# Moving start-up and top-key work off the critical engines in a gated cross-attention and expert-retrieval kernel: iota placement, query/key step order, and the top-index conversion

A Trainium2 kernel in raw Bass, reviewed for correctness before it was run.

## The reference

~~~python
import numpy as np
import jax
import jax.numpy as jnp
def _softmax(x, axis=-1):
    return jax.nn.softmax(x, axis=axis)
def _gelu(x):
    return jax.nn.gelu(x, approximate=True)
def _silu(x):
    return jax.nn.silu(x)
def _sigmoid(x):
    return jax.nn.sigmoid(x)
def _layernorm(x, axis=-1, eps=1e-05):
    m = jnp.mean(x, axis=axis, keepdims=True)
    v = jnp.var(x, axis=axis, keepdims=True)
    return (x - m) / jnp.sqrt(v + eps)
def _scatter_add(tgt, idx, src, axis=0):
    return tgt.at[idx].add(src)
def _segment_sum(src, seg, n):
    return jax.ops.segment_sum(src, seg, n)
kernel_name = 'mk_flamingo_gated_d1_seqx_r8_929586'
def setup_inputs(seed: int=0):
    np.random.seed(seed)
    _w = jnp.asarray
    def _rec_inputs():
        import jax
        import jax.numpy as jnp
        _rk = jax.random.key(seed)
        x = 7.22e-05 + 1 * jax.random.normal(jax.random.fold_in(_rk, 1), (8, 128, 256), jnp.float32)
        _lenS = 128 - jax.random.randint(jax.random.fold_in(_rk, 7), (8,), 0, max(1, 128 // 4) + 1, jnp.int32)
        _lenS2 = 128 - jax.random.randint(jax.random.fold_in(_rk, 8), (8,), 0, max(1, 128 // 4) + 1, jnp.int32)
        _ctx_1024P = jax.random.normal(jax.random.fold_in(_rk, 11), (8, 16, 128), jnp.float32)
        _ctx_1024c = jax.random.dirichlet(jax.random.fold_in(_rk, 511), 0.3 * jnp.ones((16,), jnp.float32), (8, 128))
        _ctx_1024t = jnp.einsum('bsk,bkd->bsd', _ctx_1024c, _ctx_1024P)
        _ctx_1024t = _ctx_1024t * jax.lax.rsqrt(jnp.mean(jnp.square(_ctx_1024t)) + 1e-12) * 0.953939
        ctx_1024 = -0.000673644 + 1.00013 * (_ctx_1024t + 0.3 * jax.random.normal(jax.random.fold_in(_rk, 611), (8, 128, 128), jnp.float32))
        _g = jax.random.normal(jax.random.fold_in(_rk, 9001), (2, 1), jnp.float32)
        _g = jnp.sign(_g) * jnp.maximum(jnp.abs(_g), 1.0) + (_g == 0) * 1.0
        g_xattn = _g[0]
        g_ffn = _g[1]
        return (x, ctx_1024, g_xattn, g_ffn)
    x, ctx_1024, g_xattn, g_ffn = _rec_inputs()
    def _L0_xattn_setup():
        import jax, jax.numpy as jnp
        import numpy as np
        B, S1, S2, DCA = (2, 256, 128, 16)
        QDIM, KDIM, H = (256, 128, 16)
        HD = QDIM // H
        SCALE = HD ** (-0.5)
        EPS = 1e-06
        DCA_WEIGHT = 1.0
        def _ln(t, w, b):
            m = jnp.mean(t, axis=-1, keepdims=True)
            v = jnp.var(t, axis=-1, keepdims=True)
            return (t - m) * jax.lax.rsqrt(v + EPS) * w + b
        def _attn(q, k, v):
            s = jnp.einsum('bhqd,bhkd->bhqk', q, k) * SCALE
            p = jax.nn.softmax(s, axis=-1)
            return jnp.einsum('bhqk,bhkd->bhqd', p, v)
        key = jax.random.key(seed)
        ks = jax.random.split(key, 8)
        w = lambda k, shape: jax.random.normal(k, shape, jnp.float32) * 0.02
        return {'x': jax.random.normal(ks[0], (B, S1, QDIM), jnp.float32), 'y': jax.random.normal(ks[1], (B, S2 + DCA, KDIM), jnp.float32), 'Wq': w(ks[2], (QDIM, QDIM)), 'bq': jnp.zeros((QDIM,), jnp.float32), 'Wk': w(ks[3], (KDIM, QDIM)), 'bk': jnp.zeros((QDIM,), jnp.float32), 'Wv': w(ks[4], (KDIM, QDIM)), 'bv': jnp.zeros((QDIM,), jnp.float32), 'Wkv_dca': w(ks[5], (KDIM, 2 * QDIM)), 'bkv_dca': jnp.zeros((2 * QDIM,), jnp.float32), 'qn_w': jnp.ones((HD,), jnp.float32), 'qn_b': jnp.zeros((HD,), jnp.float32), 'kn_w': jnp.ones((HD,), jnp.float32), 'kn_b': jnp.zeros((HD,), jnp.float32), 'kn_dca_w': jnp.ones((HD,), jnp.float32), 'kn_dca_b': jnp.zeros((HD,), jnp.float32), 'Wo': w(ks[6], (QDIM, QDIM)), 'bo': jnp.zeros((QDIM,), jnp.float32)}
    _L0_xattn_all = _L0_xattn_setup()
    _L0_xattn_in = {k: v for k, v in _L0_xattn_all.items() if k in ('Wq', 'bq', 'Wk', 'bk', 'Wv', 'bv', 'Wkv_dca', 'bkv_dca', 'qn_w', 'qn_b', 'kn_w', 'kn_b', 'kn_dca_w', 'kn_dca_b', 'Wo', 'bo')}
    del _L0_xattn_all
    def _L0_ffn_setup():
        import jax, jax.numpy as jnp
        import numpy as np
        from jax import lax
        D_MODEL = 256
        D_CROSS = 1024
        D_RETR = 128
        D_PRIV = 128
        N_EXPERTS = 2048
        N_HEADS = 8
        K_PER_HEAD = 8
        NUM_KEYS = int(np.sqrt(N_EXPERTS))
        BATCH, SEQ = (2, 256)
        key = jax.random.key(seed)
        ks = jax.random.split(key, 10)
        s = 0.02
        return {'hidden_states': jax.random.normal(ks[0], (BATCH, SEQ, D_MODEL), jnp.float32), 'W_up': jax.random.normal(ks[1], (D_CROSS, D_MODEL), jnp.float32) * s, 'b_up': jnp.zeros((D_CROSS,), jnp.float32), 'W_down': jax.random.normal(ks[2], (D_PRIV, D_CROSS), jnp.float32) * s, 'b_down': jnp.zeros((D_PRIV,), jnp.float32), 'W_q': jax.random.normal(ks[3], (D_RETR * N_HEADS, D_PRIV), jnp.float32) * s, 'keys': jax.random.normal(ks[4], (N_HEADS, NUM_KEYS, 2, D_RETR // 2), jnp.float32) * s, 'down_embed': jax.random.normal(ks[5], (N_EXPERTS, D_PRIV), jnp.float32) * s, 'up_embed': jax.random.normal(ks[6], (N_EXPERTS, D_MODEL), jnp.float32) * s}
    _L0_ffn_all = _L0_ffn_setup()
    _L0_ffn_in = {k: v for k, v in _L0_ffn_all.items() if k in ('W_up', 'b_up', 'W_down', 'b_down', 'W_q', 'keys', 'down_embed', 'up_embed')}
    del _L0_ffn_all
    return {'x': x, 'ctx_1024': ctx_1024, 'g_xattn': g_xattn, 'g_ffn': g_ffn, 'L0_xattn_Wq': _L0_xattn_in['Wq'], 'L0_xattn_bq': _L0_xattn_in['bq'], 'L0_xattn_Wk': _L0_xattn_in['Wk'], 'L0_xattn_bk': _L0_xattn_in['bk'], 'L0_xattn_Wv': _L0_xattn_in['Wv'], 'L0_xattn_bv': _L0_xattn_in['bv'], 'L0_xattn_Wkv_dca': _L0_xattn_in['Wkv_dca'], 'L0_xattn_bkv_dca': _L0_xattn_in['bkv_dca'], 'L0_xattn_qn_w': _L0_xattn_in['qn_w'], 'L0_xattn_qn_b': _L0_xattn_in['qn_b'], 'L0_xattn_kn_w': _L0_xattn_in['kn_w'], 'L0_xattn_kn_b': _L0_xattn_in['kn_b'], 'L0_xattn_kn_dca_w': _L0_xattn_in['kn_dca_w'], 'L0_xattn_kn_dca_b': _L0_xattn_in['kn_dca_b'], 'L0_xattn_Wo': _L0_xattn_in['Wo'], 'L0_xattn_bo': _L0_xattn_in['bo'], 'L0_ffn_W_up': _L0_ffn_in['W_up'], 'L0_ffn_b_up': _L0_ffn_in['b_up'], 'L0_ffn_W_down': _L0_ffn_in['W_down'], 'L0_ffn_b_down': _L0_ffn_in['b_down'], 'L0_ffn_W_q': _L0_ffn_in['W_q'], 'L0_ffn_keys': _L0_ffn_in['keys'], 'L0_ffn_down_embed': _L0_ffn_in['down_embed'], 'L0_ffn_up_embed': _L0_ffn_in['up_embed']}
def reference(x, ctx_1024, g_xattn, g_ffn, L0_xattn_Wq, L0_xattn_bq, L0_xattn_Wk, L0_xattn_bk, L0_xattn_Wv, L0_xattn_bv, L0_xattn_Wkv_dca, L0_xattn_bkv_dca, L0_xattn_qn_w, L0_xattn_qn_b, L0_xattn_kn_w, L0_xattn_kn_b, L0_xattn_kn_dca_w, L0_xattn_kn_dca_b, L0_xattn_Wo, L0_xattn_bo, L0_ffn_W_up, L0_ffn_b_up, L0_ffn_W_down, L0_ffn_b_down, L0_ffn_W_q, L0_ffn_keys, L0_ffn_down_embed, L0_ffn_up_embed):
    import jax
    import jax.numpy as jnp
    def _L0_xattn_ref(x, y, Wq, bq, Wk, bk, Wv, bv, Wkv_dca, bkv_dca, qn_w, qn_b, kn_w, kn_b, kn_dca_w, kn_dca_b, Wo, bo):
        import jax, jax.numpy as jnp
        import numpy as np
        B, S1, S2, DCA = (2, 256, 128, 16)
        QDIM, KDIM, H = (256, 128, 16)
        HD = QDIM // H
        SCALE = HD ** (-0.5)
        EPS = 1e-06
        DCA_WEIGHT = 1.0
        def _ln(t, w, b):
            m = jnp.mean(t, axis=-1, keepdims=True)
            v = jnp.var(t, axis=-1, keepdims=True)
            return (t - m) * jax.lax.rsqrt(v + EPS) * w + b
        def _attn(q, k, v):
            s = jnp.einsum('bhqd,bhkd->bhqk', q, k) * SCALE
            p = jax.nn.softmax(s, axis=-1)
            return jnp.einsum('bhqk,bhkd->bhqd', p, v)
        b, s1, _ = x.shape
        y_dca = y[:, -DCA:, :]
        y_main = y[:, :-DCA, :]
        kv_dca = (y_dca @ Wkv_dca + bkv_dca).reshape(b, DCA, 2, H, HD)
        k_dca = _ln(kv_dca[:, :, 0], kn_dca_w, kn_dca_b)
        v_dca = kv_dca[:, :, 1]
        s2 = y_main.shape[1]
        q = _ln((x @ Wq + bq).reshape(b, s1, H, HD), qn_w, qn_b)
        kv = jnp.concatenate([y_main @ Wk + bk, y_main @ Wv + bv], axis=-1)
        kv = kv.reshape(b, s2, H, 2 * HD)
        k = _ln(kv[..., :HD], kn_w, kn_b)
        v = kv[..., HD:]
        qT = q.transpose(0, 2, 1, 3)
        ctx = _attn(qT, k.transpose(0, 2, 1, 3), v.transpose(0, 2, 1, 3))
        ctx = ctx.transpose(0, 2, 1, 3).reshape(b, s1, QDIM)
        ctx_dca = _attn(qT, k_dca.transpose(0, 2, 1, 3), v_dca.transpose(0, 2, 1, 3))
        ctx_dca = ctx_dca.transpose(0, 2, 1, 3).reshape(b, s1, QDIM)
        ctx = ctx + DCA_WEIGHT * ctx_dca
        return ctx @ Wo + bo
    def _L0_ffn_ref(hidden_states, W_up, b_up, W_down, b_down, W_q, keys, down_embed, up_embed):
        import jax, jax.numpy as jnp
        import numpy as np
        from jax import lax
        D_MODEL = 256
        D_CROSS = 1024
        D_RETR = 128
        D_PRIV = 128
        N_EXPERTS = 2048
        N_HEADS = 8
        K_PER_HEAD = 8
        NUM_KEYS = int(np.sqrt(N_EXPERTS))
        BATCH, SEQ = (2, 256)
        b, t, _ = hidden_states.shape
        act = jax.nn.silu
        h = act(jnp.einsum('btd,cd->btc', hidden_states, W_up) + b_up)
        h = jnp.einsum('btc,pc->btp', h, W_down) + b_down
        q = jnp.einsum('btp,rp->btr', h, W_q)
        q = q.reshape(b, t, 2, N_HEADS, D_RETR // 2).transpose(2, 0, 1, 3, 4)
        sim = jnp.einsum('pbthn,hkpn->pbthk', q, keys)
        scores, idx = lax.top_k(sim, K_PER_HEAD)
        sx, sy = (scores[0], scores[1])
        ix, iy = (idx[0], idx[1])
        all_scores = (sx[..., :, None] + sy[..., None, :]).reshape(b, t, N_HEADS, K_PER_HEAD * K_PER_HEAD)
        all_indices = (ix[..., :, None] * NUM_KEYS + iy[..., None, :]).reshape(b, t, N_HEADS, K_PER_HEAD * K_PER_HEAD)
        sc, pk = lax.top_k(all_scores, K_PER_HEAD)
        indices = jnp.take_along_axis(all_indices, pk, axis=-1)
        de = down_embed[indices]
        ue = up_embed[indices]
        z = jnp.einsum('btd,bthkd->bthk', h, de)
        z = act(z * jax.nn.softmax(sc, axis=-1))
        out = jnp.einsum('bthk,bthkd->btd', z, ue)
        return out
    x = x + jnp.tanh(g_xattn[0]) * _L0_xattn_ref(_layernorm(x, axis=-1), ctx_1024, L0_xattn_Wq, L0_xattn_bq, L0_xattn_Wk, L0_xattn_bk, L0_xattn_Wv, L0_xattn_bv, L0_xattn_Wkv_dca, L0_xattn_bkv_dca, L0_xattn_qn_w, L0_xattn_qn_b, L0_xattn_kn_w, L0_xattn_kn_b, L0_xattn_kn_dca_w, L0_xattn_kn_dca_b, L0_xattn_Wo, L0_xattn_bo)
    x = x + jnp.tanh(g_ffn[0]) * _L0_ffn_ref(_layernorm(x, axis=-1), L0_ffn_W_up, L0_ffn_b_up, L0_ffn_W_down, L0_ffn_b_down, L0_ffn_W_q, L0_ffn_keys, L0_ffn_down_embed, L0_ffn_up_embed)
    return x
_drawn_inputs = setup_inputs
def setup_inputs(seed=0):
    import zlib
    import numpy as np
    out = dict(_drawn_inputs(seed))
    spreads = {'L0_xattn_bq': (0.0, 0.8),
     'L0_xattn_bk': (0.0, 0.527),
     'L0_xattn_bv': (0.0, 0.433),
     'L0_xattn_bkv_dca': (0.0, 0.32),
     'L0_xattn_qn_w': (1.0, 0.6),
     'L0_xattn_qn_b': (0.0, 0.8),
     'L0_xattn_kn_w': (1.0, 0.6),
     'L0_xattn_kn_b': (0.0, 0.8),
     'L0_xattn_kn_dca_w': (1.0, 0.6),
     'L0_xattn_kn_dca_b': (0.0, 0.8),
     'L0_xattn_bo': (0.0, 0.1),
     'L0_ffn_b_up': (0.0, 0.8),
     'L0_ffn_b_down': (0.0, 0.8)}
    factors = {'L0_xattn_Wq': 3.234,
     'L0_xattn_Wk': 2.694,
     'L0_xattn_Wv': 2.822,
     'L0_ffn_W_up': 8.0,
     'L0_ffn_W_down': 8.0,
     'L0_ffn_W_q': 8.0,
     'L0_ffn_keys': 8.0,
     'L0_ffn_down_embed': 8.0,
     'L0_ffn_up_embed': 8.0}
    for name, (base, spread) in spreads.items():
        noise = np.random.default_rng([zlib.crc32(name.encode()), seed]).standard_normal(out[name].shape)
        drawn = base * np.exp(spread * noise) if base else spread * noise
        out[name] = jnp.asarray(drawn.astype(out[name].dtype))
    for name, factor in factors.items():
        out[name] = (out[name] * factor).astype(out[name].dtype)
    return out
~~~

## The kernel before

This version passed the check below.

Parts that the change does not touch are left out, as marked.

~~~python
from contextlib import ExitStack
import concourse.bass as bass
from concourse import mybir
def gated_xattn_peer_kernel(
    nc: bass.Bass,
    x: bass.AP,
    x_t: bass.AP,
    y_t: bass.AP,
    gates: bass.AP,
    w_q: bass.AP,
    b_q: bass.AP,
    w_kv: bass.AP,
    b_kv: bass.AP,
    ln_wb: bass.AP,
    w_o: bass.AP,
    b_o: bass.AP,
    w_up_t: bass.AP,
    b_up: bass.AP,
    w_down_t: bass.AP,
    b_down: bass.AP,
    w_ret: bass.AP,
    keys_t: bass.AP,
# ... lines 23 to 26 left out
):
# ... lines 28 to 31 left out
    ALU = mybir.AluOpType
    ACT = mybir.ActivationFunctionType
    X = mybir.AxisListType.X
    P = 128
    B, S, D = x.shape
    DY, KEYS = y_t.shape[1:]
    DCA = 16
    MAIN = KEYS - DCA
    H, HD = 16, D // 16
    G = D // P
    HG = H // G
    DC = w_up_t.shape[1]
    NC = DC // P
    NK = keys_t.shape[2]
    NH, K = 8, 8
    HK = NH * K
    NE = 2048
    EC = NE // P
    PAIRS = P // 2
    QP = 16
    EPS_X, EPS_QK = 1e-5, 1e-6
    SCALE = HD ** -0.5
    ctx = ExitStack()
    with ctx:
        def sb(name, shape, dt=f32):
            return ctx.enter_context(nc.sbuf_tensor(name, shape, dt))
        def ps(name, shape, dt=f32):
            return ctx.enter_context(nc.psum_tensor(name, shape, dt))
        def sem(name):
            return ctx.enter_context(nc.semaphore(name))
# ... lines 62 to 100 left out
        SUM = HD
# ... lines 102 to 183 left out
        def s(name):
            if name not in made:
                made[name] = ctx.enter_context(nc.semaphore(name))
# ... lines 187 to 192 left out
        class Chain:
            def __init__(self, eng, name):
                self.eng, self.sem, self.base, self.n = eng, s(name), 0, 0
            def link(self, ins, meanwhile=None):
                self.n += 1
                ins.then_inc(self.sem, 1)
                if meanwhile:
                    meanwhile()
                self.eng.wait_ge(self.sem, self.base + self.n)
        def steps(eng, body, ahead, chain=None, behind=0, first=None, before={}):
            def step(t):
# ... lines 204 to 208 left out
            for t in range(-ahead if first is None else first, 1 + behind):
                count = step(t)
            done = chain.base + chain.n if chain else 0
            with eng.Fori(1 + behind, B - ahead) as t:
                if chain:
                    chain.base, chain.n = t * count + (done - (1 + behind) * count), 0
                body(t)
                assert not chain or chain.n == count
            if chain:
                chain.base, chain.n = done + (B - ahead - 1 - behind) * count, 0
            for t in range(B - ahead, B + behind):
                step(t)
        def at(t, *which):
            return isinstance(t, int) and t in which
        def there(t):
            return not isinstance(t, int) or 0 <= t < B
        sides = ((0, 0, MAIN), (1, MAIN, KEYS))
        z_bank = (5, 6, 3, 4)
# ... lines 227 to 234 left out
        def _(sp):
# ... lines 236 to 267 left out
            def spread_lo(t):
                row = lo_scratch[bass.ds(t, 1)]
                sp.wait_ge(s("lo_ready"), t + 1)
                for side in range(2):
                    sp.dma_start(row[:, :, side, :].rearrange("a j k -> (a j) k"),
                                 lo_bf[side * PAIRS:(side + 1) * PAIRS, :]).then_inc(s("lo_stored"), 16)
                sp.wait_ge(s("lo_stored"), (t + 1) * 32)
                reuse(sp, "pick_r_ready", t)
                sp.dma_start(lo_all[:, :, :].rearrange("p a b -> p (a b)"),
                             row.rearrange("a j s k -> a (j s k)").broadcast_to([P, PAIRS * P])).then_inc(s("lo_all_in"), 16)
            def store(t):
                sp.wait_ge(s("y_ready"), t + 1)
# ... lines 280 to 288 left out
        def _(pool):
# ... lines 290 to 294 left out
            link(pool.memset(ident[:, :], 0.0))
            pool.affine_select(out=ident[:, :], in_=ident[:, :], compare_op=ALU.not_equal, fill=1.0, base=0,
                               pattern=[[-1, P]], channel_multiplier=1).then_inc(s("ident_ready"), 1)
            link(pool.memset(head_mask[:, :], 1.0))
            link(pool.affine_select(out=head_mask[:, :], in_=head_mask[:, :], compare_op=ALU.is_ge, fill=0.0,
                                    base=0, pattern=[[-HD, HG]], channel_multiplier=1))
            link(pool.affine_select(out=head_mask[:, :], in_=head_mask[:, :], compare_op=ALU.is_ge, fill=0.0,
                                    base=HD - 1, pattern=[[HD, HG]], channel_multiplier=-1))
            link(pool.memset(side_mask[:, :], 1.0))
            link(pool.affine_select(out=side_mask[:, 0:1], in_=side_mask[:, 0:1], compare_op=ALU.is_ge, fill=0.0,
                                    base=MAIN - 1, pattern=[[0, 1]], channel_multiplier=-1))
            pool.affine_select(out=side_mask[:, 1:2], in_=side_mask[:, 1:2], compare_op=ALU.is_ge, fill=0.0,
                               base=-MAIN, pattern=[[0, 1]], channel_multiplier=1).then_inc(s("side_mask_ready"), 1)
            pool.memset(mean_w[:, :], 1.0 / D).then_inc(s("mean_w_ready"), 1)
            link(pool.memset(side_rows[:, :], 1.0))
            link(pool.affine_select(out=side_rows[:, :], in_=side_rows[:, :], compare_op=ALU.is_ge, fill=0.0,
                                    base=0, pattern=[[1, P]], channel_multiplier=-MAIN))
            pool.affine_select(out=side_rows[:, :], in_=side_rows[:, :], compare_op=ALU.is_ge, fill=0.0,
                               base=MAIN - 1, pattern=[[-1, P]], channel_multiplier=P).then_inc(s("side_rows_ready"), 1)
            pool.wait_ge(s("xvar_ready"), 1)
            pool.tensor_tensor(xrstd[:, 0:1], xvar[:, 0:1], minus_half[:, 0:1], ALU.pow).then_inc(s("xrstd_ready"), 1)
            pool.wait_ge(s("xvar_ready"), 2)
            pool.tensor_tensor(xrstd[:, 1:B], xvar[:, 1:B], minus_half[:, 1:B], ALU.pow).then_inc(s("xrstd_ready"), 1)
            pool.wait_ge(s("bo_ready"), 1)
            pool.tensor_tensor(x1[:, :, :], x1[:, :, :], bo_t[:, :].unsqueeze(1).broadcast_to([P, B, D]), ALU.add).then_inc(s("x1_ready"), 1)
            pool.iota(iota_p[:, :], pattern=[[0, 1]], base=0, channel_multiplier=1, allow_small_or_imprecise_dtypes=True)
            pool.iota(iota8[:, :, :], pattern=[[1, K], [0, 2 * HK]], base=0, channel_multiplier=0, allow_small_or_imprecise_dtypes=True)
            pool.iota(iota_hi[:, :, :], pattern=[[1, 2 * EC], [0, PAIRS]], base=0, channel_multiplier=0,
                      allow_small_or_imprecise_dtypes=True).then_inc(s("iota_ready"), 1)
            def iota_quarter(quarter):
                rows = slice(quarter * P // 4, (quarter + 1) * P // 4)
                pool.iota(iota_lo[:, rows, :], pattern=[[1, P // 4], [0, PAIRS]], base=quarter * P // 4, channel_multiplier=0,
                          allow_small_or_imprecise_dtypes=True).then_inc(s("iota_ready"), 1)
            def diagonals(t):
                pool.wait_ge(s("k_t_ready"), 2 * (t + 1))
                for g in range(G):
                    reuse(pool, "scores_ready", G * t + (g + 1 - G))
                    pool.tensor_tensor(k_diag[:, g, :, :], k_t[:, g, :].unsqueeze(1).broadcast_to([P, HG, P]),
                                       head_mask[:, :].unsqueeze(2).broadcast_to([P, HG, P]), ALU.mult).then_inc(s("k_diag_ready"), 1)
            def rstd_x1(t):
                pool.wait_ge(s("var1_ready"), t + 1)
                reuse(pool, "xn1_ready", t)
                link(pool.tensor_tensor(rstd1[:, :], var1[:, :], minus_half[:, 0:1], ALU.pow))
                wait_apart(pool, "pool_passed")
                pool.tensor_scalar(shift1[:, :], mv1[:, 0:1], rstd1[:, 0:1], -1.0, ALU.mult, ALU.mult).then_inc(s("rstd1_ready"), 1)
            def attention(t):
                if there(t + 1):
                    diagonals(t + 1)
                if there(t - 1):
                    rstd_x1(t - 1)
                for quarter, step in enumerate((0, 1, B - 2, B - 1)):
                    if at(t, step):
                        iota_quarter(quarter)
            steps(pool, attention, 2, chain, behind=1)
        @block.scalar
        def _(act):
            act.wait_ge(s("gate_in"), 32)
            act.activation(gate[:, :], gate_in[:, :], ACT.Tanh).then_inc(s("gate_ready"), 1)
            act.wait_ge(s("wb_in"), 16)
            def take_v(t):
                act.wait_ge(s("v_ps"), t + 1)
                if at(t, 0):
                    act.wait_ge(s("side_mask_ready"), 1)
                for side in range(2):
                    act.activation(v_ext[:, bass.ds(t, 1), :, side, 0:HD].rearrange("p b h d -> p (b h) d"),
                                   bank[2][:, 0:D].rearrange("p (h d) -> p h d", d=HD), ACT.Copy,
                                   scale=side_mask[:, side:side + 1]).then_inc(s("v_ready"), 1)
            def squares(t):
                act.wait_ge(s("qk_ready"), t + 1)
                reuse(act, "qk_ss_ready", t)
# ... lines 365 to 379 left out
            def take_prob(t, g):
# ... lines 381 to 383 left out
                act.activation(prob_t[:, hs, :].rearrange("p h c -> p (h c)"), wide[:, g * HG * P:(g + 1) * HG * P],
                               ACT.Copy).then_inc(s("prob_t_ready"), 1)
            def take_ctx(t):
                act.wait_ge(s("ctx_t_ps"), t + 1)
                reuse(act, "attn_ps", t)
                act.activation(ctx_t[:, :, :].rearrange("p g c -> p (g c)"), bank[3][:, 0:D], ACT.Copy).then_inc(s("ctx_t_ready"), 1)
            def norm_x1(t):
                act.wait_ge(s("rstd1_ready"), t + 1)
                reuse(act, "xn1_t_ps", t)
                act.activation(xn1[:, :].unsqueeze(1), x1[:, bass.ds(t, 1), :], ACT.Identity, scale=rstd1[:, 0:1],
                               bias=shift1[:, 0:1]).then_inc(s("xn1_ready"), 1)
            def take_xn1(t):
                act.wait_ge(s("xn1_t_ps"), t + 1)
                act.activation(xn1_t[:, :, bass.ds(t * P, P)], bank[xn1_bank(t)][:, 0:D].rearrange("p (g c) -> p g c", c=P),
                               ACT.Copy).then_inc(s("xn1_t_ready"), 1)
            def attention(t):
                if there(t - 1):
                    take_ctx(t - 1)
                if there(t):
                    exps(t, 1)
                if there(t + 1):
                    take_qk(t + 1)
                if there(t + 2):
                    squares(t + 2)
                if at(t, B - 1):
                    silu_up(0, 0)
                    silu_up(0, 1)
                if there(t):
                    take_prob(t, 0)
                    take_prob(t, 1)
                if at(t, B - 1):
                    take_hp(0)
                if there(t + 2):
                    take_v(t + 2)
                if there(t - 1) and not at(t, B):
                    norm_x1(t - 1)
                if there(t + 1):
                    exps(t + 1, 0)
                if there(t - 1) and not at(t, B):
                    take_xn1(t - 1)
            def take_simw():
                act.wait_ge(s("simw_ps"), 2)
                for side in range(2):
                    for odd in range(2):
                        act.activation(simw[:, side * NH * NK:(side + 1) * NH * NK].rearrange("p (h o k) -> p h o k", o=2, k=NK)[:, :, odd, :],
                                       bank[4 + side + 2 * odd][:, 0:NH // 2 * NK].rearrange("p (h k) -> p h k", k=NK), ACT.Copy).then_inc(s("simw_ready"), 1)
            def silu_up(t, half):
                if half == 0 and at(t, 0):
                    act.wait_ge(s("ffn_in"), 64)
                reuse(act, "down_ps", t)
# ... lines 434 to 439 left out
                act.wait_ge(s("down_ps"), t + 1)
                act.activation(hp_t[:, bass.ds(t * P, P)], bank[down_bank(t)][:, 0:P], ACT.Identity, bias=bdown_sb[:, 0:1]).then_inc(s("hp_ready"), 1)
                reuse(act, "sim_ps", t)
                act.activation(hp[:, :], bank[down_bank(t)][:, 0:P], ACT.Identity, bias=bdown_sb[:, 0:1]).then_inc(s("hp_ready"), 1)
            def part_z(t, part, q):
                left = ("z_ps", "z_rest_ps", "z_low_ps")[part]
                if part == q == 0:
                    reuse(act, "z_sel_ps", 4 * t)
                act.wait_ge(s(left), 4 * t + q + 1)
                act.activation(z_part[:, part, :, 4 * q:4 * q + 4].rearrange("p t c -> p c t"),
                               bank[z_bank[q]].rearrange("p (c t) -> p c t", t=P),
                               ACT.Copy).then_inc(s(("z_top_ready", "z_mid_ready", "z_low_ready")[part]), 1)
            def exp_best(t):
                act.wait_ge(s("bshift_ready"), t + 1)
                reuse(act, "by_token_ready", t)
                act.activation(bexp[:, :, :], bshift[:, :, :], ACT.Exp).then_inc(s("bexp_ready"), 1)
            def take_by_k(t):
                act.wait_ge(s("by_k_ps"), t + 1)
                reuse(act, "pick_k_ready", t)
                reuse(act, "act_in_ready", t)
                for side in range(2):
                    rows = slice(side * PAIRS, (side + 1) * PAIRS)
                    src = bank[2].rearrange("p (i t) -> p i t", t=P)[rows, :, side * PAIRS:(side + 1) * PAIRS]
                    act.activation(lo_hi_k[rows, :, :], src[:, 0:2, :], ACT.Copy).then_inc(s("by_k_ready"), 1)
                    act.activation(prob_k[rows, :], src[:, 2, :], ACT.Copy).then_inc(s("by_k_ready"), 1)
            def tanh_act(t):
                act.wait_ge(s("act_in_ready"), t + 1)
                reuse(act, "wt_hi_ready", t)
                act.activation(act_tanh[:, :], act_in[:, :], ACT.Tanh, scale=0.5).then_inc(s("act_tanh_ready"), 1)
            def take_wt(t, q):
# ... lines 470 to 472 left out
                for side in range(2):
                    act.activation(
                        wt_e[:, :, side * PAIRS + q * QP:side * PAIRS + (q + 1) * QP].rearrange("p c j -> p j c"),
                        bank[scatter_bank(t)[q]].rearrange("p (j s c) -> p j s c", s=2, c=EC)[:, :, side, :],
                        ACT.Copy).then_inc(s("wt_e_ready"), 1)
            def numbers(t):
                act.wait_ge(s("part_ready"), t + 1)
                reuse(act, "by_k_ps", t)
                act.activation(by_token[:, 0, :, :], part_u[:, 0:1, :].broadcast_to([P, 2, HK]), ACT.Copy)
                act.activation(by_token[:, 1, 0, :], part_u[:, 1, :], ACT.Copy)
                act.activation(by_token[:, 1, 1, :], part_u[:, 1, :], ACT.Copy, bias=float(EC)).then_inc(s("numbers_ready"), 1)
            def experts(t):
                if there(t + 2):
                    silu_up(t + 2, 0)
                if there(t):
                    tanh_act(t)
                if there(t + 2):
                    silu_up(t + 2, 1)
                if there(t + 1):
                    part_z(t + 1, 0, 0)
                    part_z(t + 1, 0, 1)
                if at(t, -1):
                    norm_x1(B - 1)
                    take_xn1(B - 1)
                if there(t + 2):
                    take_hp(t + 2)
                if at(t, -1):
                    exp_best(0)
                    numbers(0)
                if there(t + 1):
                    for part, q in ((1, 0), (1, 1), (0, 2), (2, 0), (2, 1), (0, 3)):
                        part_z(t + 1, part, q)
                    take_by_k(t + 1)
                if at(t, B - 2):
                    for part, q in ((1, 2), (1, 3), (2, 2), (2, 3)):
                        part_z(B - 1, part, q)
                if there(t):
                    take_wt(t, 0)
                    take_wt(t, 1)
                if there(t + 1) and not at(t, B - 2):
                    part_z(t + 1, 1, 2)
                    part_z(t + 1, 1, 3)
                if there(t):
                    take_wt(t, 2)
                    take_wt(t, 3)
                if there(t + 1) and not at(t, B - 2):
                    part_z(t + 1, 2, 2)
                    part_z(t + 1, 2, 3)
                if there(t + 2):
                    exp_best(t + 2)
                    numbers(t + 2)
            steps(act, attention, 2, behind=1, before={-1: take_simw})
            steps(act, experts, 2, first=-1)
        @block.vector
        def _(dve):
            chain = Chain(dve, "dve_step")
            link = chain.link
            dve.wait_ge(s("wqkv_in"), 80)
            tensors = [wq_sb[:, 0, :], wq_sb[:, 1, :], wkv_sb[:, 0, 0:D], wkv_sb[:, 1, 0:D], bqk[:, 0:D], bqk[:, D:2 * D]]
            tensors = [a.rearrange("p (h d) -> p h d", d=HD) for a in tensors]
            for i, a in enumerate(tensors):
                last = dve.tensor_reduce(means[:, i, :], a, X, ALU.add)
# ... lines 535 to 653 left out
            def top_keys(t):
                dve.wait_ge(s("sim_ps"), t + 1)
                wait_apart(dve, "dve_passed")
                sims = [bank[sim_bank(t)[side]][:, h * NK:(h + 1) * NK] for side in range(2) for h in range(NH)]
                for i, sim in enumerate(sims):
                    last = dve.max(top_v[:, i, :], sim)
                link(last)
                wait_apart(dve, "dve_passed")
                for i, sim in enumerate(sims):
                    last = dve.max_index(top_i[:, i, :], top_v[:, i, :], sim)
                last.then_inc(s("top_ready"), 1)
                dve.tensor_tensor(sums[:, :, :, :], top_v[:, 0:NH, :].unsqueeze(3).broadcast_to([P, NH, K, K]),
                                  top_v[:, NH:2 * NH, :].unsqueeze(2).broadcast_to([P, NH, K, K]), ALU.add)
                dve.wait_ge(s("top_ready"), t + 1)
                link(dve.tensor_copy(top_f[:, :, :], top_i[:, :, :].rearrange("p g a -> p a g")))
                wait_apart(dve, "dve_passed")
            def top_experts(t):
                for h in range(NH):
                    last = dve.max(best[:, h, :], sums[:, h, :, :].rearrange("p a b -> p (a b)"))
                link(last)
                dve.tensor_tensor(bshift[:, :, :], best[:, :, :], best[:, :, 0:1].broadcast_to([P, NH, K]), ALU.subtract).then_inc(s("bshift_ready"), 1)
                for h in range(NH):
                    last = dve.max_index(pick[:, h, :], best[:, h, :], sums[:, h, :, :].rearrange("p a b -> p (a b)"))
                link(last)
                flat = pick[:, :, :].rearrange("p h k -> p (h k)")
                dve.tensor_scalar(pick2[:, 0, :], flat, 3, None, ALU.logical_shift_right)
                link(dve.tensor_scalar(pick2[:, 1, :], flat, K - 1, None, ALU.bitwise_and))
                link(dve.tensor_copy(pick2f[:, :].rearrange("p (k s h) -> p k s h", s=2, h=NH), pick2[:, :, :].rearrange("p s (h k) -> p k s h", k=K)))
                link(dve.tensor_tensor(one_hot[:, :, :], iota8[:, :, :], pick2f[:, :].unsqueeze(1).broadcast_to([P, K, 2 * HK]), ALU.is_equal))
                def sum_exps():
                    dve.wait_ge(s("bexp_ready"), t + 1)
                    dve.tensor_reduce(bsum[:, :], bexp[:, :, :], X, ALU.add)
                def invert_sums():
                    dve.reciprocal(brec[:, :], bsum[:, :])
                def probabilities():
                    reuse(dve, "by_k_ps", t)
                    for side in range(2):
                        last = dve.tensor_tensor(by_token[:, 2, side, :].rearrange("p (h k) -> p h k", k=K), bexp[:, :, :],
                                                 brec[:, :].unsqueeze(2).broadcast_to([P, NH, K]), ALU.mult)
                    last.then_inc(s("by_token_ready"), 1)
                link(dve.tensor_tensor(chosen[:, :, :].rearrange("p a (k g) -> p a k g", k=K), one_hot[:, :, :].rearrange("p a (k g) -> p a k g", k=K),
                                       top_f[:, :, :].unsqueeze(2).broadcast_to([P, K, K, 2 * NH]), ALU.mult))
                sum_exps()
                link(dve.tensor_reduce(side_i[:, :, :, :].rearrange("p k s h -> p (k s h)"), chosen[:, :, :].rearrange("p a x -> p x a"), X, ALU.add))
# ... lines 698 to 701 left out
                dve.tensor_scalar(part_u[:, 0, :], expert_u[:, :], P - 1, None, ALU.bitwise_and)
                dve.tensor_scalar(part_u[:, 1, :], expert_u[:, :], 7, None, ALU.logical_shift_right).then_inc(s("part_ready"), 1)
                probabilities()
                dve.wait_ge(s("part_ready"), t + 1)
                reuse(dve, "lo_stored", 32 * t)
                dve.tensor_copy(lo_bf[:, :], part_u[:, 0, :]).then_inc(s("lo_ready"), 1)
            def mask_rows(t):
                dve.wait_ge(s("lo_all_in"), 16 * (t + 1))
                reuse(dve, "z_sel_ps", 4 * t)
                dve.tensor_scalar(pick_r[:, :, :], lo_all[:, :, :], iota_p[:, 0:1], None, ALU.is_equal).then_inc(s("pick_r_ready"), 1)
            def mask_hi(t):
                dve.wait_ge(s("by_k_ready"), 4 * (t + 1))
                reuse(dve, "wt_hi_ready", t)
                dve.tensor_tensor(pick_hi[:, :, :], lo_hi_k[:, 1:2, :].broadcast_to([P, 2 * EC, PAIRS]), iota_hi[:, :, :],
                                  ALU.is_equal).then_inc(s("pick_hi_ready"), 1)
            def mask_k(t, quarter):
                rows = slice(quarter * P // 4, (quarter + 1) * P // 4)
                reuse(dve, "wt_e_ps", 4 * t)
                last = dve.tensor_tensor(pick_k[:, rows, :], lo_hi_k[:, 0:1, :].broadcast_to([P, P // 4, PAIRS]), iota_lo[:, rows, :], ALU.is_equal)
                if quarter == 3:
                    last.then_inc(s("pick_k_ready"), 1)
            def select_z(t):
                dve.wait_ge(s("pick_hi_ready"), t + 1)
                for q in range(4):
                    dve.wait_ge(s("z_sel_ps"), 4 * t + q + 1)
                    for side in range(2):
                        rows = slice(side * PAIRS, (side + 1) * PAIRS)
                        last = dve.tensor_tensor(z_sel[rows, q * QP:(q + 1) * QP, :],
                                                 bank[gather_bank(t)[q]].rearrange("p (j s c) -> p j s c", s=2, c=EC)[rows, :, side, :],
                                                 pick_hi[rows, side * EC:(side + 1) * EC, q * QP:(q + 1) * QP].rearrange("p c j -> p j c"), ALU.mult)
                    last.then_inc(s("z_sel_read"), 1)
                dve.wait_ge(s("z_sel_read"), 4 * (t + 1))
                link(dve.tensor_reduce(z_k[:, :], z_sel[:, :, :], X, ALU.add))
                dve.tensor_tensor(act_in[:, :], z_k[:, :], prob_k[:, :], ALU.mult).then_inc(s("act_in_ready"), 1)
            def weights(t, meanwhile):
# ... lines 737 to 747 left out
                for i in range(pieces):
                    pairs = slice(i * PAIRS // pieces, (i + 1) * PAIRS // pieces)
                    for part in range(3):
                        last = dve.tensor_tensor(wt_hi[:, part, :, pairs], pick_hi[:, :, pairs],
                                                 wt_part[:, part:part + 1, pairs].broadcast_to([P, 2 * EC, PAIRS // pieces]), ALU.mult)
                    last.then_inc(s("wt_hi_ready"), 1)
            def finish(t):
# ... lines 755 to 758 left out
            def experts(t):
                if there(t):
                    select_z(t)
                    weights(t, lambda i: mask_k(t, i))
                if there(t + 1) and not at(t, -1):
                    if not at(t, B - 2):
                        mask_rows(t + 1)
                    mask_hi(t + 1)
                if there(t + 2):
                    top_keys(t + 2)
                    top_experts(t + 2)
                if at(t, -1):
                    mask_rows(0)
                    mask_hi(0)
                if at(t, B - 1):
                    finish(t - 1)
                if there(t) and not at(t, B - 2):
                    finish(t)
            def first_top_keys():
                dve.wait_ge(s("ctx_t_ps"), B)
                top_keys(0)
            steps(dve, attention, 2, chain, behind=1, before={B: first_top_keys})
            dve.wait_ge(s("iota_ready"), 5)
            top_experts(0)
            steps(dve, experts, 2, chain, first=-1)
        @block.tensor
        def _(pe):
            mm = pe.matmul
            def transpose(to, what):
                return pe.transpose(to, what, ident[:, :])
            def queries_keys(t):
                pe.wait_ge(s("tile_in"), 48 * (t + 1))
                reuse(pe, "qk_ready", t)
                reuse(pe, "pv_read", t - 2)
                for g in range(G):
                    mm(bank[1][:, 0:D], x_tile[:, g, :], wq_sb[:, g, :], start=g == 0, stop=g == G - 1)
                mm(bank[1][:, D:2 * D], y_main[:, :], wkv_sb[:, 0, 0:D], start=True, stop=False)
                mm(bank[1][:, D:2 * D], y_dca[:, :], wkv_sb[:, 1, 0:D], start=False, stop=True).then_inc(s("qk_ps"), 1)
            def values(t):
                if at(t, 0):
                    pe.wait_ge(s("bv_in"), 16)
                reuse(pe, "v_ready", 2 * t)
                mm(bank[2][:, 0:D], y_main[:, :], wkv_sb[:, 0, D:2 * D], start=True, stop=False)
                mm(bank[2][:, 0:D], y_dca[:, :], wkv_sb[:, 1, D:2 * D], start=False, stop=False)
                mm(bank[2][:, 0:D], side_rows[:, :], bv_sb[:, :], start=False, stop=True).then_inc(s("v_ps"), 1)
            def turn_qk(t):
                flat = qkn[:, :, :].rearrange("p h d -> p (h d)")
                pe.wait_ge(s("qkn_ready"), t + 1)
# ... lines 807 to 811 left out
            def scores(t, g):
# ... lines 813 to 817 left out
                for half in range(2):
                    last = mm(bank[4 + 2 * g + half], q_t[:, g, :],
                              k_diag[:, g, half * HG // 2:(half + 1) * HG // 2, :].rearrange("p h c -> p (h c)"), start=True, stop=True)
                last.then_inc(s("scores_ready"), 1)
            def turn_prob(t, g):
# ... lines 823 to 826 left out
            def context(t):
                pe.wait_ge(s("qk_ready"), min(t + 3, B) if isinstance(t, int) else t + 3)
                pe.wait_ge(s("v_ready"), 2 * min(t + 3, B) if isinstance(t, int) else 2 * (t + 3))
                for g in range(G):
                    pe.wait_ge(s("prob_t_ready"), G * t + g + 1)
                    for h in range(HG):
                        last = mm(bank[1 + g][:, h * 2 * (HD + 1):(h + 1) * 2 * (HD + 1)], prob_t[:, g * HG + h, :],
                                  v_ext[:, bass.ds(t, 1), g * HG + h, :, :].rearrange("p b s d -> p (b s d)"), start=True, stop=True)
                    last.then_inc(s("pv_ps"), 1)
            def turn_ctx(t):
# ... lines 837 to 848 left out
                    last = mm(bank[0][:, 0:D], ctx_t[:, g, :], wo_sb[:, g, :], start=g == 0, stop=g == G - 1)
                last.then_inc(s("attn_ps"), 1)
            def turn_xn1(t):
                pe.wait_ge(s("xn1_ready"), t + 1)
                pe.wait_ge(s("q_t_ready"), min(t + 3, B) if isinstance(t, int) else t + 3)
                pe.wait_ge(s("ctx_t_ready"), t + 1)
                if at(t, B - 1):
                    pe.wait_ge(s("x1_done"), B)
                for g in range(G):
                    last = transpose(bank[xn1_bank(t)][:, g * P:(g + 1) * P], xn1[:, g * P:(g + 1) * P])
                last.then_inc(s("xn1_t_ps"), 1)
            def attention(t):
                if there(t + 2):
                    queries_keys(t + 2)
                if there(t - 1):
                    project(t - 1)
                if there(t + 1):
                    turn_qk(t + 1)
                if at(t, B - 1):
                    layer_up(0)
                if there(t):
                    turn_prob(t, 0)
                    turn_prob(t, 1)
                if there(t + 2):
                    values(t + 2)
                if there(t + 1):
                    scores(t + 1, 0)
                if at(t, B - 1):
                    layer_down(0)
                if there(t):
                    context(t)
                if at(t, B - 1):
                    similarities(0)
                if there(t - 1) and not at(t, B):
                    turn_xn1(t - 1)
                if there(t + 1):
# ... lines 885 to 893 left out
            def fold_keys():
                pe.wait_ge(s("ret_in"), 32)
                for i in range(2 * NH):
                    rows = slice(i % 2 * (P // 2), (i % 2 + 1) * (P // 2))
                    h = i % NH // 2
                    last = mm(bank[4 + i // NH + i % 2 * 2][:, h * NK:(h + 1) * NK], wret_sb[rows, i // 2, :], keys_sb[rows, i // 2, :], start=True, stop=True)
                    if i >= 2 * NH - 2:
                        last.then_inc(s("simw_ps"), 1)
            def layer_up(t):
# ... lines 903 to 909 left out
                for half in range(2):
                    if half == 1 and at(t, 1):
                        pe.wait_ge(s("top_ready"), 1)
                    for c in range(NC // 2):
                        i = half * NC // 2 + c
# ... lines 915 to 927 left out
            def similarities(t):
                pe.wait_ge(s("hp_ready"), 2 * (t + 1))
                if at(t, 1):
                    pe.wait_ge(s("xn1_t_ready"), B)
                reuse(pe, "top_ready", t)
                for side in range(2):
                    last = mm(bank[sim_bank(t)[side]][:, 0:NH * NK], hp[:, :], simw[:, side * NH * NK:(side + 1) * NH * NK], start=True, stop=True)
                last.then_inc(s("sim_ps"), 1)
            def inner(t, q):
                if q == 0:
                    reuse(pe, "z_sel_read", 4 * t)
                if q >= 2 and there(t + 1):
                    pe.wait_ge(s("h_t_ready"), 2 * t + (q + 1))
                elif q >= 2:
                    reuse(pe, "z_low_ready", 4 * t)
                for c in range(4):
                    last = mm(bank[z_bank[q]][:, c * P:(c + 1) * P], down_sb[:, 4 * q + c, :], hp_t[:, bass.ds(t * P, P)],
                              start=c == 0, stop=c == 3, skip_group_check=True)
                last.then_inc(s("z_ps"), 1)
            def take_off(t, part, q):
                pe.wait_ge(s(("z_top_ready", "z_mid_ready")[part]), 4 * t + q + 1)
                mm(bank[z_bank[q]].rearrange("p (c t) -> p c t", t=P), minus_ident[:, :], z_part[:, part, :, 4 * q:4 * q + 4].rearrange("p t c -> p c t"),
                   start=False, stop=True, skip_group_check=True).then_inc(s(("z_rest_ps", "z_low_ps")[part]), 1)
            def turn_by_token(t):
                pe.wait_ge(s("by_token_ready"), t + 1)
# ... lines 953 to 958 left out
            def gather(t):
# ... lines 960 to 962 left out
                for q in range(4):
                    if q == 3 and not at(t, B - 1):
                        pe.wait_ge(s("z_sel_read"), 4 * t + 1)
                    for j in range(QP):
                        pair = q * QP + j
                        for part in range(3):
                            last = mm(bank[gather_bank(t)[q]][:, j * 2 * EC:(j + 1) * 2 * EC].rearrange("p (s c) -> p s c", c=EC), pick_r[:, pair, :],
                                      z_part[:, part, :, :].rearrange("p (s j) c -> p s j c", s=2)[:, :, pair, :], start=part == 0, stop=part == 2)
                    last.then_inc(s("z_sel_ps"), 1)
            def scatter(t, q):
                if q == 0:
# ... lines 974 to 977 left out
                    if at(t, B - 2):
                        pe.wait_ge(s("top_ready"), B)
                if at(t, B - 1):
                    pe.wait_ge(s("wt_hi_ready"), t + 1 + q)
# ... lines 982 to 1043 left out
def kernel(**inputs):
# ... lines 1045 to 1049 left out
    D, H, HD, P, DCA = 256, 16, 16, 128, 16
# ... lines 1051 to 1055 left out
    laid = {
# ... lines 1057 to 1064 left out
        "ln_wb": np.stack([np.tile(v, P // HD) for v in xn], 1),
# ... lines 1066 to 1078 left out
    for name, v in laid.items():
        v = np.ascontiguousarray(v)
        arrays[name] = v
        args.append(nc.dram_tensor(name, v.shape, _mybir.dt.from_np(v.dtype), kind="ExternalInput").ap())
    scratch = nc.dram_tensor("lo_scratch", (8, 64, 2, 64), _mybir.dt.bfloat16, kind="Internal").ap()
    out = nc.dram_tensor("out", (8, P, D), _mybir.dt.float32, kind="ExternalOutput").ap()
# ... lines 1085 to 1088 left out
~~~

## The change

The change shortens the start of the attention loop and relieves VectorE in the expert loop. GpSimd builds its iota tables inside the attention steps instead of before them, with `iota_hi` last. TensorE turns the first queries and keys before it projects the second tile, and ScalarE takes the squares earlier in the steady state. The conversion of `top_i` to `top_f` moves from VectorE to a new ScalarE function `take_top`, which signals `top_f_ready`.

~~~diff
--- before.py
+++ after.py
@@ -316,12 +316,8 @@
             pool.wait_ge(s("xvar_ready"), 2)
             pool.tensor_tensor(xrstd[:, 1:B], xvar[:, 1:B], minus_half[:, 1:B], ALU.pow).then_inc(s("xrstd_ready"), 1)
             pool.wait_ge(s("bo_ready"), 1)
             pool.tensor_tensor(x1[:, :, :], x1[:, :, :], bo_t[:, :].unsqueeze(1).broadcast_to([P, B, D]), ALU.add).then_inc(s("x1_ready"), 1)
-            pool.iota(iota_p[:, :], pattern=[[0, 1]], base=0, channel_multiplier=1, allow_small_or_imprecise_dtypes=True)
-            pool.iota(iota8[:, :, :], pattern=[[1, K], [0, 2 * HK]], base=0, channel_multiplier=0, allow_small_or_imprecise_dtypes=True)
-            pool.iota(iota_hi[:, :, :], pattern=[[1, 2 * EC], [0, PAIRS]], base=0, channel_multiplier=0,
-                      allow_small_or_imprecise_dtypes=True).then_inc(s("iota_ready"), 1)
             def iota_quarter(quarter):
                 rows = slice(quarter * P // 4, (quarter + 1) * P // 4)
                 pool.iota(iota_lo[:, rows, :], pattern=[[1, P // 4], [0, PAIRS]], base=quarter * P // 4, channel_multiplier=0,
                           allow_small_or_imprecise_dtypes=True).then_inc(s("iota_ready"), 1)
@@ -341,8 +337,14 @@
                 if there(t + 1):
                     diagonals(t + 1)
                 if there(t - 1):
                     rstd_x1(t - 1)
+                if at(t, -1):
+                    pool.iota(iota_p[:, :], pattern=[[0, 1]], base=0, channel_multiplier=1, allow_small_or_imprecise_dtypes=True)
+                    pool.iota(iota8[:, :, :], pattern=[[1, K], [0, 2 * HK]], base=0, channel_multiplier=0, allow_small_or_imprecise_dtypes=True)
+                if at(t, B):
+                    pool.iota(iota_hi[:, :, :], pattern=[[1, 2 * EC], [0, PAIRS]], base=0, channel_multiplier=0,
+                              allow_small_or_imprecise_dtypes=True).then_inc(s("iota_ready"), 1)
                 for quarter, step in enumerate((0, 1, B - 2, B - 1)):
                     if at(t, step):
                         iota_quarter(quarter)
             steps(pool, attention, 2, chain, behind=1)
@@ -400,12 +402,14 @@
                 if there(t - 1):
                     take_ctx(t - 1)
                 if there(t):
                     exps(t, 1)
+                if there(t + 2) and not at(t, -1):
+                    squares(t + 2)
                 if there(t + 1):
                     take_qk(t + 1)
-                if there(t + 2):
-                    squares(t + 2)
+                if at(t, -1):
+                    squares(1)
                 if at(t, B - 1):
                     silu_up(0, 0)
                     silu_up(0, 1)
                 if there(t):
@@ -448,8 +452,12 @@
                 act.wait_ge(s(left), 4 * t + q + 1)
                 act.activation(z_part[:, part, :, 4 * q:4 * q + 4].rearrange("p t c -> p c t"),
                                bank[z_bank[q]].rearrange("p (c t) -> p c t", t=P),
                                ACT.Copy).then_inc(s(("z_top_ready", "z_mid_ready", "z_low_ready")[part]), 1)
+            def take_top(t):
+                act.wait_ge(s("top_ready"), t + 1)
+                reuse(act, "lo_ready", t)
+                act.activation(top_f[:, :, :], top_i[:, :, :].rearrange("p g a -> p a g"), ACT.Copy).then_inc(s("top_f_ready"), 1)
             def exp_best(t):
                 act.wait_ge(s("bshift_ready"), t + 1)
                 reuse(act, "by_token_ready", t)
                 act.activation(bexp[:, :, :], bshift[:, :, :], ACT.Exp).then_inc(s("bexp_ready"), 1)
@@ -496,8 +504,9 @@
                     take_xn1(B - 1)
                 if there(t + 2):
                     take_hp(t + 2)
                 if at(t, -1):
+                    take_top(0)
                     exp_best(0)
                     numbers(0)
                 if there(t + 1):
                     for part, q in ((1, 0), (1, 1), (0, 2), (2, 0), (2, 1), (0, 3)):
@@ -518,8 +527,9 @@
                 if there(t + 1) and not at(t, B - 2):
                     part_z(t + 1, 2, 2)
                     part_z(t + 1, 2, 3)
                 if there(t + 2):
+                    take_top(t + 2)
                     exp_best(t + 2)
                     numbers(t + 2)
             steps(act, attention, 2, behind=1, before={-1: take_simw})
             steps(act, experts, 2, first=-1)
@@ -664,9 +674,8 @@
                 last.then_inc(s("top_ready"), 1)
                 dve.tensor_tensor(sums[:, :, :, :], top_v[:, 0:NH, :].unsqueeze(3).broadcast_to([P, NH, K, K]),
                                   top_v[:, NH:2 * NH, :].unsqueeze(2).broadcast_to([P, NH, K, K]), ALU.add)
                 dve.wait_ge(s("top_ready"), t + 1)
-                link(dve.tensor_copy(top_f[:, :, :], top_i[:, :, :].rearrange("p g a -> p a g")))
                 wait_apart(dve, "dve_passed")
             def top_experts(t):
                 for h in range(NH):
                     last = dve.max(best[:, h, :], sums[:, h, :, :].rearrange("p a b -> p (a b)"))
@@ -678,8 +687,9 @@
                 flat = pick[:, :, :].rearrange("p h k -> p (h k)")
                 dve.tensor_scalar(pick2[:, 0, :], flat, 3, None, ALU.logical_shift_right)
                 link(dve.tensor_scalar(pick2[:, 1, :], flat, K - 1, None, ALU.bitwise_and))
                 link(dve.tensor_copy(pick2f[:, :].rearrange("p (k s h) -> p k s h", s=2, h=NH), pick2[:, :, :].rearrange("p s (h k) -> p k s h", k=K)))
+                dve.wait_ge(s("top_f_ready"), t + 1)
                 link(dve.tensor_tensor(one_hot[:, :, :], iota8[:, :, :], pick2f[:, :].unsqueeze(1).broadcast_to([P, K, 2 * HK]), ALU.is_equal))
                 def sum_exps():
                     dve.wait_ge(s("bexp_ready"), t + 1)
                     dve.tensor_reduce(bsum[:, :], bexp[:, :, :], X, ALU.add)
@@ -710,8 +720,10 @@
                 reuse(dve, "z_sel_ps", 4 * t)
                 dve.tensor_scalar(pick_r[:, :, :], lo_all[:, :, :], iota_p[:, 0:1], None, ALU.is_equal).then_inc(s("pick_r_ready"), 1)
             def mask_hi(t):
                 dve.wait_ge(s("by_k_ready"), 4 * (t + 1))
+                if at(t, 0):
+                    dve.wait_ge(s("iota_ready"), 5)
                 reuse(dve, "wt_hi_ready", t)
                 dve.tensor_tensor(pick_hi[:, :, :], lo_hi_k[:, 1:2, :].broadcast_to([P, 2 * EC, PAIRS]), iota_hi[:, :, :],
                                   ALU.is_equal).then_inc(s("pick_hi_ready"), 1)
             def mask_k(t, quarter):
@@ -777,9 +789,9 @@
             def first_top_keys():
                 dve.wait_ge(s("ctx_t_ps"), B)
                 top_keys(0)
             steps(dve, attention, 2, chain, behind=1, before={B: first_top_keys})
-            dve.wait_ge(s("iota_ready"), 5)
+            dve.wait_ge(s("iota_ready"), 4)
             top_experts(0)
             steps(dve, experts, 2, chain, first=-1)
         @block.tensor
         def _(pe):
@@ -857,13 +869,15 @@
                 for g in range(G):
                     last = transpose(bank[xn1_bank(t)][:, g * P:(g + 1) * P], xn1[:, g * P:(g + 1) * P])
                 last.then_inc(s("xn1_t_ps"), 1)
             def attention(t):
+                if at(t, -1):
+                    turn_qk(0)
                 if there(t + 2):
                     queries_keys(t + 2)
                 if there(t - 1):
                     project(t - 1)
-                if there(t + 1):
+                if there(t + 1) and not at(t, -1):
                     turn_qk(t + 1)
                 if at(t, B - 1):
                     layer_up(0)
                 if there(t):
~~~

## The check

The check is the build for the chip, then a run in the instruction-level simulator with its race detector on. The run must end, and the outputs must be finite and agree with the reference within bounds. The ways it can end:

A. it passes
B. a data race: two accesses to the same memory (SBUF, PSUM or DRAM) that nothing orders, a PSUM bank conflict among them
C. a semaphore race: a wait that different increments can meet, or an increment or clear that is not ordered with a wait and can change what the wait sees
D. deadlock or hang: instructions wait on each other for ever, whether the build finds the cycle, the simulator stops, or the run times out
E. NaN or inf turns up in an output or on the way
F. wrong values: finite, but they differ from the reference by more than the check allows
G. a read of memory that was never written or still holds another tile's data, or an access out of bounds
H. the build refuses the kernel: no space, an operand or instruction that the hardware rules do not allow, or a check of the builder such as low-precision accumulation
I. the chip stops the program with an error

## The review, before the run

The version is traced engine by engine, with B = 8.

**`iota_ready`.** `steps(pool, attention, 2, chain, behind=1)` runs -2..1, a loop over 2..5, then 6, 7, 8, so `at(t, -1)` and `at(t, B)` are both reached.
- The four quarters (steps 0, 1, 6, 7) give counts 1 to 4, and `iota_hi` at step 8 gives 5. All come from one in-order engine.
- `iota_p` and `iota8` carry no increment, but quarter 0 follows them in the same queue.
- `dve.wait_ge(s("iota_ready"), 4)` therefore covers `iota8`, `iota_p` and `iota_lo`.
- `iota_hi` is read only in `mask_hi`, whose first call, `mask_hi(0)`, waits for 5. Safe.

**`top_f`.** ScalarE writes it; VectorE reads it in `chosen`.
- RAW: `dve.wait_ge(s("top_f_ready"), t + 1)` stands before `one_hot`, hence before `chosen`.
- WAR: `reuse(act, "lo_ready", t)` waits for the end of `top_experts(t-1)`, well after the linked `chosen`.
- Counts: `take_top` runs for 0 and 1 at step -1, then for 2..7 at steps 0..5. This matches `top_experts`.

**`top_i`.** `take_top` waits on `top_ready`. VectorE rewrites `top_i` only after `top_experts` has waited for `top_f_ready`. Safe. An integer source into an `ACT.Copy` already occurs in `numbers`, and the indices are small.

**Deadlock in the experts.** `take_top` stands directly before `exp_best`. VectorE already needed `exp_best` of the same trip a few instructions later, so no new cycle appears.

**Attention order.**
- ScalarE's `squares(t + 2)` needs `queries_keys(t + 2)`, which is TensorE's first work in a steady step, so taking it before `take_qk(t + 1)` is sound.
- At -1 TensorE now needs `qkn_ready >= 1` before it issues `queries_keys(1)`. This hangs only if VectorE waits for the second `qk_ps` before normalising item 0. VectorE's attention body is not shown. ScalarE's matching special case suggests that the order was considered.

**Chain counts.** One link fewer in every `top_keys`, so the count taken at step 0 still equals the loop body's. Safe.

**`sums`, the place of least trust.** The deleted line `link(dve.tensor_copy(top_f...))` did two jobs. It made `top_f`, and being issued after `dve.tensor_tensor(sums...)`, its completion and the wait in `link` also proved that `sums` had landed. What remains in `top_keys` is:
- the last `max_index`, which increments `top_ready`;
- `tensor_tensor(sums...)`, which carries no increment;
- `dve.wait_ge(s("top_ready"), t + 1)`, met by an instruction issued before `sums`;
- `wait_apart(dve, "dve_passed")`.

`top_experts` then begins with `dve.max(best[:, h, :], sums[:, h, :, :]...)`. The new `top_f_ready` wait comes only after those reads, and it stems from `top_ready` anyway.

`wait_apart` takes no count, so it can hardly wait on a rising semaphore. In the printed code it always follows a wait or a `link`, which suggests that it only separates a wait from the next instruction.

The Trainium skill's VectorE page says that the drain between VectorE operations does not make a same-engine read-after-write safe. This code acts on that: `best`, `pick`, `pick2` and `one_hot` each get a `link` before their reader.

Item 0 may be covered, since `first_top_keys` runs before attention step 8, whose links probably come later than `sums`. In `experts(-1)`, `top_keys(1)` is followed at once by `top_experts(1)` with nothing between. Steps 0 to 5 repeat it. The race detector should report the VectorE write of `sums` against the VectorE read. The repair is to `link` the `sums` instruction.

Chances: A 12%, B 74%, C 2%, D 8%, E 1%, F 1%, G 1%, H 1%, I 0%.

Forecast: B

## The result

The version failed with a data race.

~~~text
RaceCondition: Single-core race (core 0)
READ(area5) without proper synchronization with prior op WRITE(area5) which is DVE instruction #398, but this READ is only synchronized with DVE instructions through #397.
Prior Instruction I-1427 : DVE TensorTensor out=[dt.float32@area5_set:[[1408, 128], [1, 512]]] in=[dt.float32@top_v_set:[[128, 128], [1, 64], [0, 8]], dt.float32@top_v_set+64:[[128, 128], [8, 8], [0, 8], [1, 8]]] op=AluOpType.add 
Current Instruction I-1430 : DVE Max out=[dt.float32@best_set:[[64, 128], [1, 8]]] in=[dt.float32@area5_set:[[1408, 128], [1, 64]]] 
~~~

## The repair

A later version passed the same check. Against the failing version:

~~~diff
--- before.py
+++ after.py
@@ -662,24 +662,23 @@
                 if there(t + 1):
                     softmax_shift(t + 1, 1)
             def top_keys(t):
                 dve.wait_ge(s("sim_ps"), t + 1)
                 wait_apart(dve, "dve_passed")
                 sims = [bank[sim_bank(t)[side]][:, h * NK:(h + 1) * NK] for side in range(2) for h in range(NH)]
                 for i, sim in enumerate(sims):
                     last = dve.max(top_v[:, i, :], sim)
                 link(last)
-                wait_apart(dve, "dve_passed")
+                dve.tensor_tensor(sums[:, :, :, :], top_v[:, 0:NH, :].unsqueeze(3).broadcast_to([P, NH, K, K]),
+                                  top_v[:, NH:2 * NH, :].unsqueeze(2).broadcast_to([P, NH, K, K]), ALU.add)
                 for i, sim in enumerate(sims):
                     last = dve.max_index(top_i[:, i, :], top_v[:, i, :], sim)
                 last.then_inc(s("top_ready"), 1)
-                dve.tensor_tensor(sums[:, :, :, :], top_v[:, 0:NH, :].unsqueeze(3).broadcast_to([P, NH, K, K]),
-                                  top_v[:, NH:2 * NH, :].unsqueeze(2).broadcast_to([P, NH, K, K]), ALU.add)
                 dve.wait_ge(s("top_ready"), t + 1)
                 wait_apart(dve, "dve_passed")
             def top_experts(t):
                 for h in range(NH):
                     last = dve.max(best[:, h, :], sums[:, h, :, :].rearrange("p a b -> p (a b)"))
                 link(last)
                 dve.tensor_tensor(bshift[:, :, :], best[:, :, :], best[:, :, 0:1].broadcast_to([P, NH, K]), ALU.subtract).then_inc(s("bshift_ready"), 1)
                 for h in range(NH):
                     last = dve.max_index(pick[:, h, :], best[:, h, :], sums[:, h, :, :].rearrange("p a b -> p (a b)"))
~~~

## Which parts matter

Each of these was run through the same check:

- only the part of the repair at lines 671 to 671 (from `wait_apart(dve, "dve_passed")`) of the failing version: failed with a data race ("RaceCondition: Single-core race (core 0) / WRITE(area5) without proper synchronization with prior op WRITE(area5) which is DVE instruction #314, but this WRITE is only synchronized with DVE instructions through #313. / Prior Instruction I-1316 : DVE TensorTensor wait:S[dve_step]>=132 out=[dt.float32@area5_set:[[1408, 128], [1, 512]]] in=[dt.float32@top_v_set:[[128, 128], [1, 64], [0, 8]], dt.float32@top_v_set+64:[[128, 128], [8, 8], [0, 8], [1, 8]]] op=AluOpType.add ")
- only the part of the repair at lines 675 to 676 (from `dve.tensor_tensor(sums[:, :, :, :], top_v[:, 0:NH, :].unsqueeze(3).bro`) of the failing version: gave wrong values ("output 0 (8, 128, 256): relative error 1.049e+00 (under 2e-2 is asked for); farthest at (7, 82, 12): -0.8070261478424072 for -45.40189743041992")

## Why

The fault lies in `top_keys`. After the change it ends in this order:

1. The sixteen `dve.max_index(top_i[:, i, :], top_v[:, i, :], sim)`, the last of which does `last.then_inc(s("top_ready"), 1)`.
2. `dve.tensor_tensor(sums[:, :, :, :], ...)`, which increments nothing.
3. `dve.wait_ge(s("top_ready"), t + 1)`, then `wait_apart(dve, "dve_passed")`.

`top_experts` then opens with `last = dve.max(best[:, h, :], sums[:, h, :, :]...)`. The wait on `top_ready` is met by an instruction issued before `sums`, so it says nothing about `sums` itself.

The tool's numbers agree. The prior operation, the add into `area5`, is DVE instruction #398, and the read by `DVE Max` is synchronised only through #397. In code order the DVE instruction just before the add is the last `max_index`, the one that raises `top_ready`.

Before the change, the deleted line `link(dve.tensor_copy(top_f[:, :, :], ...))` stood after the add. Its increment and the wait inside `link` covered every earlier DVE instruction, `sums` included. Moving the conversion to ScalarE took that wait away. The new `dve.wait_ge(s("top_f_ready"), t + 1)` does not replace it. It stands after all the reads of `sums`, and ScalarE raises that semaphore after waiting on `top_ready`.

The repair moves the add in front of the `max_index` loop, directly after `link(last)`, which already orders `top_v`. The add is then older than the instruction that raises `top_ready`. The existing wait covers `sums` as well as `top_i`, and no new semaphore is needed. This orders the read behind the write; it does not merely silence the check.

The runs of parts show that the two halves are one move:
- With only line 671 replaced, the add stands twice, before and after the `max_index` loop. The check reports a write of `area5` against an earlier write, #314, synchronised only through #313. That prior add carries `wait:S[dve_step]>=132`, which fits the first copy, right behind the wait of `link`. The second copy has no wait between itself and the first. The current instruction of that report is not printed.
- With only lines 675 to 676 removed, `sums` is never computed. The reads find whatever `area5` held, and the relative error is 1.049e+00.

The repair also drops the `wait_apart` that followed `link(last)`. Whether it could have stayed beside the moved add was not run.

The other edits remain in the version that passed: the iota placement, the ScalarE order, `take_top` and its semaphore, and the early `turn_qk(0)`. The passing run shows that none of them had to be undone.

The evidence does not show what `wait_apart` emits, only that it gives no ordering for `sums`. Putting `link` on the add where it stood should also order the read, at the cost of a wait; not run.

## On a chip

Possibly, but harm here is not shown: the Trainium skill's VectorE page reports measured stale reads between two consecutive VectorE operations with no semaphore, and says that one intervening operation removes them. By the code, the first `max` reads only the first 64 of the 512 elements of `sums`, while the stale part measured for a tile was its tail, which here is first read by the eighth `max`. Whether this read would return old bytes is therefore open, but nothing in the printed code guarantees fresh ones.

## The review in hindsight

The review was right. The deciding step was to ask what else the deleted line did: it "did two jobs", making `top_f` and proving that `sums` had landed. It then listed what remained and saw that the `top_ready` wait is "met by an instruction issued before `sums`". The tool's pair #398 and #397 says the same.

It closed the way out through `wait_apart` by inference from its missing count argument, since its body is left out. The report agrees that `wait_apart` does not order the read.

Its doubt about `turn_qk(0)` standing ahead of `queries_keys(1)` did not come true: the repaired version keeps that order and passes. Its proposed repair, to `link` the `sums` instruction, differs from the one that passed and was not run.

## What to carry to other kernels

When an instruction that carries a semaphore increment and wait is deleted or moved to another engine, list every earlier unsignalled write on the old engine that its completion also covered. For each wait meant to cover an unsignalled write of the signalling engine, find the instruction that raises it and check that it is a compute instruction or a drain, or stands behind a wait or drain of that engine that already covers the write, and that the write was issued on that engine no later than it; for a DMA, issue order does not show completion. An unsignalled VectorE write can be covered without a new wait by issuing it before the VectorE instruction that already signals, as the passing repair does, if its inputs are already ordered at that point and the earlier readers and writers of its output are known to be done. On VectorE, program order alone is not enough for a read after a write.
